# A change to a kernel

A Trainium2 kernel in Tile. Each change is traced through the code before it is run; then its result is given, and at the end why.

## The inputs

From the reference program:

~~~python
kernel_name = 'mk_gnn_ffn_d1_gnn_r8_9b7e7c'
~~~

The reference program's inputs, by name, type and shape:

~~~text
x: float32 [1250, 768]
src: int32 [21250]
dst: int32 [21250]
L0_gnn_W1: float32 [1024, 768]
L0_gnn_att_src1: float32 [8, 128]
L0_gnn_att_dst1: float32 [8, 128]
L0_gnn_b1: float32 [1024]
L0_gnn_W2: float32 [768, 1024]
L0_gnn_att_src2: float32 [1, 768]
L0_gnn_att_dst2: float32 [1, 768]
L0_gnn_b2: float32 [768]
L0_ffn_fc1_w: float32 [384, 768]
L0_ffn_fc1_b: float32 [384]
L0_ffn_fc2_w: float32 [768, 384]
L0_ffn_fc2_b: float32 [768]
L0_ffn_gate_pair: float32 [6, 2, 768]
L0_ffn_atom_in_w: float32 [5, 384, 768]
L0_ffn_atom_in_b: float32 [5, 384]
L0_ffn_atom_out_w: float32 [5, 768, 384]
L0_ffn_atom_out_b: float32 [5, 768]
L0_ffn_balance_bias: float32 [6, 2]
~~~

## The kernel

This version passes the check below. Parts that the changes do not touch are left out, as marked.

~~~python
from contextlib import ExitStack
import numpy as np
import concourse.bacc as bacc
import concourse.bass as bass
import concourse.tile as tile
from concourse import mybir
from concourse._compat import with_exitstack
from concourse.bass_utils import run_bass_kernel_spmd
from concourse.masks import make_identity
F32 = mybir.dt.float32
BF16 = mybir.dt.bfloat16
F16 = mybir.dt.float16
I32 = mybir.dt.int32
U16 = mybir.dt.uint16
AF = mybir.ActivationFunctionType
OP = mybir.AluOpType
AX = mybir.AxisListType
N = 1250
D = 768
E = 21250
H1, C1 = 8, 128
F1 = H1 * C1
HID = 384
NCLS = 6
NATOM = 5
B = 125
NB = N // B
EC = E // B
KD = D // 128
KH = HID // 128
LN_EPS = 1e-5
DEN_EPS = 1e-16
SLOPE = 0.2
CPB = EC // NB
MARGIN = 2
HALF = 64
WINDOWS = (
    (-MARGIN, -(-CPB * HALF // B) + MARGIN), (CPB * HALF // B - MARGIN, CPB + MARGIN)
)
NW = N + 128 - B + 1
ABSENT = 1e30
# ... lines 42 to 67 left out
):
    nc = tc.nc
    def pool(name, bufs=1, space=None, stack=ctx):
        if space is None:
            return stack.enter_context(tc.tile_pool(name=name, bufs=bufs, reuse_waits="tile"))
        return stack.enter_context(tc.tile_pool(name=name, bufs=bufs, space=space))
    const = pool("const")
    big = pool("big")
    dram = pool("dram", space=bass.MemoryType.DRAM)
    psum = pool("psum", space=bass.MemoryType.PSUM)
    mm_pool = [None]
    def ps_mm(name):
        return mm_pool[0].tile([128, 512], F32, tag="mm", name=name)
    def ps_tr(name):
        return psum.tile([128, 512], F32, tag="tr", bufs=2, name=name)
    def load_rows(t, a, eng=None):
        eng = eng or nc.sync
        eng.dma_start(t[:112], a[:112])
        eng.dma_start(t[112:B], a[112:B])
    def store_rows(a, t, eng=None):
        eng = eng or nc.sync
        eng.dma_start(a[:112], t[:112])
        eng.dma_start(a[112:B], t[112:B])
    graph = ExitStack()
    gpool = pool("graph", stack=graph)
    early = ExitStack()
    ep = pool("early", stack=early)
    psum_a = pool("psum_a", bufs=3, space=bass.MemoryType.PSUM, stack=early)
    mm_pool[0] = psum_a
    def ps_count(name):
        return psum_a.tile([128, 3 * 512], F32, tag="count", bufs=1, name=name)
    src_i = ep.tile([B, EC], I32, name="src_i")
    dst_i = ep.tile([B, EC], I32, name="dst_i")
    nc.sync.dma_start(dst_i, dst)
    nc.sync.dma_start(src_i, src)
    first_i = ep.tile([B, NB, CPB], I32, name="first_i")
    last_i = ep.tile([B, NB, CPB], I32, name="last_i")
    def halves_of(r):
        return [
            2 * o + j for o in (-1, 0, 1) for j in range(2)
            if WINDOWS[j][0] <= r - CPB * o < WINDOWS[j][1]
        ]
    def start_of(half):
        return half // 2 * B + half % 2 * HALF
    for t, bounds in (
        (first_i, [start_of(halves_of(r)[0]) for r in range(CPB)]),
# ... lines 114 to 123 left out
    node_i = ep.tile([B, NW], I32, tag="full", bufs=1, name="node_i")
    nc.gpsimd.iota(node_i, pattern=[[1, NW]], base=0, channel_multiplier=0)
    absent = gpool.tile([B, NB, N], BF16, name="absent")
    ct = gpool.tile([B, NB, N], U16, name="ct")
    ones = ep.tile([B, 1], F32, name="ones")
    nc.vector.memset(ones, 1.0)
    big_pos = ep.tile([B, 1], F32, name="big_pos")
    nc.vector.memset(big_pos, ABSENT)
    ident = const.tile([128, 128], F32, name="ident")
    make_identity(nc, ident)
    x_in = {}
    def load_x(b):
        x_in[b] = ep.tile([B, D], F32, tag="x", bufs=2, name=f"x{b}")
        load_rows(x_in[b], x[b * B : (b + 1) * B])
    b1c = const.tile([128, H1], F32, name="b1c")
    nc.sync.dma_start(b1c, b1)
    att = ep.tile([128, H1, 2 * H1], F32, name="att")
    nc.sync.dma_start(att, att1.rearrange("p h t g -> p h (t g)"))
    load_x(0)
    load_x(1)
    src_f = ep.tile([B, EC], F32, name="src_f")
    dst_f = ep.tile([B, EC], F32, name="dst_f")
    outside = ep.tile([B, EC], F32, name="outside")
    n_i = ep.tile([1, 1], I32, name="n_i")
    with tc.high_priority():
        nc.vector.tensor_copy(dst_f, dst_i)
        below = ep.tile([B, EC], F32, name="below")
        n_out = ep.tile([B, 1], F32, name="n_out")
        nc.vector.tensor_tensor(below, dst_f, first_i.rearrange("p b c -> p (b c)"), OP.is_lt)
        nc.vector.tensor_tensor(outside, dst_f, last_i.rearrange("p b c -> p (b c)"), OP.is_ge)
        nc.vector.scalar_tensor_tensor(
            outside, outside, 1.0, below, op0=OP.mult, op1=OP.add, accum_out=n_out
        )
        n_p = ps_tr("n_out_p")
        nc.tensor.matmul(n_p[:1, :1], n_out, ones, start=True, stop=True)
        nc.vector.tensor_copy(n_i, n_p[:1, :1])
        n_val = nc.values_load(n_i[:1, :1], min_val=0, max_val=E)
    nc.vector.tensor_copy(src_f, src_i)
    node = ep.tile([B, NW], F16, name="node")
    nc.vector.tensor_copy(node, node_i)
    def one_hot(name, col, nodes, tag, bufs):
        t = ep.tile([B, nodes.shape[-1]], BF16, tag=tag, bufs=bufs, name=name)
        nc.vector.tensor_scalar(t, nodes, col, None, op0=OP.is_equal)
        return t
    hot = {}
    def hot_chunk(c):
        halves = [h + c // CPB * 2 for h in halves_of(c % CPB)]
        halves = [h for h in halves if 0 <= h < 2 * NB]
        of = one_hot(f"of{c}", src_f[:, c : c + 1], node[:, :N], "of", 11)
        n0 = start_of(halves[0])
        w = start_of(halves[-1]) + HALF - n0
        to = ep.tile([B, 3 * HALF], BF16, tag="to", bufs=12, name=f"to{c}")
        nc.vector.tensor_scalar(
            to[:, :w], node[:, n0 : n0 + w], dst_f[:, c : c + 1], None, op0=OP.is_equal
        )
        return of, to, n0
    def count_block(b):
        p = ps_count(f"count{b}")
        spans = [(max(0, CPB * b + lo), min(EC, CPB * b + hi)) for lo, hi in WINDOWS]
        for i in range(max(hi - lo for lo, hi in WINDOWS)):
            now = [(j, CPB * b + WINDOWS[j][0] + i) for j in range(2)]
            now = [(j, c) for j, c in now if spans[j][0] <= c < spans[j][1]]
            for _, c in now:
                if c not in hot:
                    hot[c] = hot_chunk(c)
            for c0 in range(0, N, 512):
                c1 = min(N, c0 + 512)
                for j, c in now:
                    of, to, n0 = hot[c]
                    o = start_of(2 * b + j) - n0
                    nc.tensor.matmul(
                        p[HALF * j : HALF * (j + 1), c0:c1], to[:, o : o + HALF], of[:, c0:c1],
                        start=(c == spans[j][0]), stop=(c == spans[j][1] - 1),
                    )
        use_count(p[:B, :N], b, f"w{b}")
    def use_count(c, b, name):
        full = ep.tile([B, N], F32, tag="full", bufs=1, name=f"full_{name}")
        act_copy(full, c)
        nc.scalar.activation(absent[:, b], full, AF.Relu, bias=big_pos, scale=-ABSENT)
        transpose_blocks(
            lambda g, m: ct[:, g : g + m, b * B : (b + 1) * B],
            lambda i: full[:, i * B : (i + 1) * B],
            NB, B, B, 4, f"ctp_{name}", act_copy,
        )
    def count_all():
        count = absent.bitcast(U16)
        nc.vector.memset(count, 0)
        with tc.For_i(0, EC, 1) as c:
            cols = ep.tile([B, 2], F32, name="cols")
            for i, t in enumerate((src_f, dst_f)):
                nc.vector.tensor_copy(cols[:, i : i + 1], t[:, bass.ds(c, 1)])
            of = one_hot("g_src", cols[:, 0:1], node[:, :N], "of", 11)
            to = one_hot("g_dst", cols[:, 1:2], node[:, :N], "of", 11)
            for b in range(NB):
                p = ps_count(f"g_count{b}")
                for c0 in range(0, N, 512):
                    c1 = min(N, c0 + 512)
                    nc.tensor.matmul(
                        p[:B, c0:c1], to[:, b * B : (b + 1) * B], of[:, c0:c1], start=True, stop=True
                    )
                nc.vector.tensor_tensor(count[:, b], p[:B, :N], count[:, b], OP.add)
        for b in range(NB):
            use_count(count[:, b], b, f"g{b}")
    def layernorm_stats(mv, t, sp, name):
        st = sp.tile([B, 2, 6], F32, tag="st", bufs=2, name=name)
        for i in range(2):
            nc.vector.bn_stats(st[:, i], t[:, i * 384 : (i + 1) * 384])
        nc.vector.bn_aggr(mv, st)
    def transpose_blocks(dst_of, src_of, n, rows, cols, per, name, evac):
        for g in range(0, n, per):
            m = min(per, n - g)
            p = ps_tr(f"{name}_{g}")
            pv = p[:cols, : m * rows].rearrange("p (c j) -> p c j", c=m)
            for i in range(m):
                nc.tensor.transpose(pv[:, i, :], src_of(g + i), ident[:rows, :rows])
            evac(dst_of(g, m), pv)
    def act_copy(o, i):
        nc.scalar.activation(o, i, AF.Copy)
    vt = [ps_mm(f"vt{g}") for g in range(2)]
    for h in range(H1):
        w1h = ep.tile([128, D], F32, tag="w1h", bufs=2, name=f"w1h{h}")
        nc.sync.dma_start(w1h, w1[h * C1 : (h + 1) * C1])
        for g in range(2):
            nc.tensor.matmul(
                vt[g][: 2 * H1, :384], att[:, h], w1h[:, g * 384 : (g + 1) * 384],
                start=(h == 0), stop=(h == H1 - 1),
            )
    vt_s = ep.tile([2 * H1, D], F32, tag="w1h", bufs=2, name="vt_s")
    for g in range(2):
        act_copy(vt_s[:, g * 384 : (g + 1) * 384], vt[g][: 2 * H1, :384])
    v = ep.tile([128, KD, 2 * H1], F32, name="v")
    transpose_blocks(
        lambda g, m: v[:, g : g + m, :], lambda i: vt_s[:, i * 128 : (i + 1) * 128],
        KD, 2 * H1, 128, KD, "vp", act_copy,
    )
    w1s = big.tile([128, KD, F1], F32, tag="w", name="w1s")
    for g in range(2):
        nc.sync.dma_start(
            w1s[:, :, g * 512 : (g + 1) * 512],
            w1t[:, g * 512 : (g + 1) * 512].rearrange("(k p) f -> p k f", p=128),
        )
    HW = NB * (C1 + 1)
    groups, h1v = [], []
    def new_group():
        t = big.tile([128, 4, HW], F32, tag="g", bufs=2, name=f"g{len(groups)}")
        groups.append(t)
        h1v.append(t[:B].rearrange("p h (b c) -> p h b c", c=C1 + 1))
        nc.gpsimd.memset(h1v[-1][:, :, :, C1 : C1 + 1], 1.0)
    rows4 = big.tile([128, 4, HW], F32, tag="g", bufs=2, name="rows4")
    new_group()
    a1 = const.tile([B, 2, H1, NB], F32, name="a1")
    xt = big.tile([128, KD, N], F32, tag="t", name="xt")
    def norm_block1(b):
        if b + 2 < NB:
            load_x(b + 2)
        xb = x_in.pop(b)
        mv = ep.tile([B, 2], F32, tag="mv", bufs=2, name=f"mv{b}")
        layernorm_stats(mv, xb, ep, f"st{b}")
        rstd = ep.tile([B, 1], F32, tag="rstd", bufs=2, name=f"rstd{b}")
        nc.vector.tensor_scalar(rstd, mv[:, 1:2], LN_EPS, None, op0=OP.add)
        nc.scalar.activation(rstd, rstd, AF.Sqrt)
        nc.vector.reciprocal(rstd, rstd)
        shift = ep.tile([B, 1], F32, tag="shift", bufs=2, name=f"shift{b}")
        nc.vector.scalar_tensor_tensor(shift, mv[:, 0:1], -1.0, rstd, op0=OP.mult, op1=OP.mult)
        nc.scalar.activation(xb, xb, AF.Identity, bias=shift, scale=rstd)
        c = slice(b * B, (b + 1) * B)
        transpose_blocks(
            lambda g, m: xt[:, g : g + m, c], lambda i: xb[:, i * 128 : (i + 1) * 128],
            KD, B, 128, 3, f"xtp{b}", act_copy,
        )
        p = ps_mm(f"a1p{b}")
        for k in range(KD):
            nc.tensor.matmul(
                p[:B, : 2 * H1], xt[:, k, c], v[:, k, :], start=(k == 0), stop=(k == KD - 1)
            )
        act_copy(a1[:, :, :, b], p[:B, : 2 * H1].rearrange("p (t h) -> p t h", t=2))
    def h1_block(g, b):
        p = ps_mm(f"h1p{b}_{g}")
        for k in range(KD):
            nc.tensor.matmul(
                p[:B], xt[:, k, b * B : (b + 1) * B], w1s[:, k, g * 512 : (g + 1) * 512],
                start=(k == 0), stop=(k == KD - 1),
            )
        act_copy(h1v[g][:, :, b, :C1], p[:B].rearrange("p (h c) -> p h c", h=4))
    for b in range(NB):
        norm_block1(b)
    def rows_to_dram(cols, n, name, sp):
        p = ps_tr(f"{name}_p")
        nc.tensor.transpose(p[:n, :B], cols, ident[:B, :B])
        s = sp.tile([80, B], F32, tag="rowst", bufs=2, name=f"{name}_s")
        nc.vector.tensor_copy(s[:n], p[:n, :B])
        d = dram.tile([n, B], F32, name=f"{name}_d")
        nc.sync.dma_start(d, s[:n])
        return d
    def low_high(a_s, shape, name):
        lo = const.tile(shape, F32, name=f"{name}_lo")
        nc.vector.tensor_scalar(lo, a_s, SLOPE, None, op0=OP.mult)
        hi = const.tile(shape, F32, name=f"{name}_hi")
        nc.vector.tensor_scalar(hi, a_s, 1.0 - SLOPE, None, op0=OP.mult)
        return lo, hi
    as1_d = rows_to_dram(a1[:, 0].rearrange("p h b -> p (h b)"), H1 * NB, "as1", ep)
    as1_lo, as1_hi = low_high(a1[:, 0], [B, H1, NB], "as1")
    class Head:
        pass
    def load_source_row(hd, sp, as_d, r0, name, row=None, bufs=2):
        hd.src_row = row
        if row is None:
            hd.src_row = sp.tile([B, N], F32, tag="src_row", bufs=bufs, name=f"srow_{name}")
        nc.sync.dma_start(
            hd.src_row, as_d[r0 : r0 + NB].rearrange("b p -> (b p)").partition_broadcast(B)
        )
        hd.top = sp.tile([B, NB], F32, tag=f"top_{name}", name=f"top_{name}")
    unused = gpool.tile([B, N], BF16, name="unused")
    def top_of_block(hd, b):
        nc.vector.tensor_tensor_reduce(
            out=unused, in0=hd.src_row, in1=absent[:, b], scale=1.0, scalar=-ABSENT,
            op0=OP.subtract, op1=OP.max, accum_out=hd.top[:, b : b + 1],
        )
    def load_destination_rows(hd, sp, a_dst, name, bufs):
        u = sp.tile([B, NB], F32, tag="u", bufs=2, name=f"u_{name}")
        nc.vector.tensor_add(u, hd.top, a_dst)
        nc.vector.scalar_tensor_tensor(u, u, SLOPE, u, op0=OP.mult, op1=OP.max)
        r = sp.tile([B, 2, NB], F32, tag="r", bufs=2, name=f"r_{name}")
        nc.vector.tensor_sub(r[:, 0], a_dst, u)
        nc.vector.scalar_tensor_tensor(r[:, 1], a_dst, SLOPE, u, op0=OP.mult, op1=OP.subtract)
        d = rows_to_dram(r.rearrange("p t b -> p (t b)"), 2 * NB, f"r_{name}", sp)
        hd.rows = sp.tile([B, 2, N], F32, tag="rows", bufs=bufs, name=f"rows_{name}")
        nc.sync.dma_start(
            hd.rows.rearrange("p t n -> p (t n)"), d.rearrange("b p -> (b p)").partition_broadcast(B)
        )
    def weights(o, hd, lo, hi, s, c0, c1):
        nc.vector.scalar_tensor_tensor(
            o, hd.rows[:, 0, c0:c1], hi, hd.rows[:, 1, c0:c1], op0=OP.add, op1=OP.max
        )
        nc.scalar.activation(o, o, AF.Exp, bias=lo, scale=1.0)
        nc.vector.scalar_tensor_tensor(o, o, 1.0, ct[:, s, c0:c1], op0=OP.min, op1=OP.mult)
    heads = [Head() for _ in range(H1)]
    for h in range(4):
        load_source_row(heads[h], gpool, as1_d, h * NB, f"h{h}", rows4[:B, h, :N])
    def first_tops(blocks, hs=range(4)):
        for b in blocks:
            for h in hs:
                top_of_block(heads[h], b)
    for b in range(NB):
        count_block(b)
        h1_block(0, b)
        if b < NB - 1:
            first_tops([b])
    with tc.If(n_val > 0):
        count_all()
        first_tops(range(NB - 1))
    early.close()
    mm_pool[0] = pool("psum_b", bufs=6, space=bass.MemoryType.PSUM)
    attn = ExitStack()
    ap = pool("attn", stack=attn)
    for h in range(2):
        first_tops([NB - 1], [h])
        load_destination_rows(heads[h], ap, a1[:, 1, h], f"h{h}", 2)
    first_tops([NB - 1], [2, 3])
    new_group()
    fill = [lambda b=b: h1_block(1, b) for b in range(NB)]
    for h in (4, 5):
        load_source_row(heads[h], ap, as1_d, h * NB, f"h{h}")
        for b in range(NB):
            top_of_block(heads[h], b)
    for _ in range(5):
        fill.pop(0)()
    tops = []
    for h in (6, 7):
        tops.append(lambda h=h: load_source_row(heads[h], ap, as1_d, h * NB, f"h{h}"))
        tops += [lambda h=h, b=b: top_of_block(heads[h], b) for b in range(NB)]
    PER = 3
    NG = -(-NB // PER)
    def finish_head(h, acc):
        rec = ap.tile([B, NB], F32, tag="rec", bufs=2, name=f"rec{h}")
        avs = []
        for g in range(NG):
            n = min(PER, NB - g * PER)
            avs.append(acc[g][:B, : n * (C1 + 1)].rearrange("p (j c) -> p j c", j=n))
            nc.vector.tensor_scalar(
                rec[:, g * PER : g * PER + n], avs[g][:, :, C1], DEN_EPS, None, op0=OP.add
            )
        nc.vector.reciprocal(rec, rec)
        for g in range(NG):
            n = min(PER, NB - g * PER)
            av = avs[g]
            on = ap.tile([B, PER, C1], F32, tag="on", bufs=3, name=f"on{h}_{g}")
            for j in range(n):
                d = g * PER + j
                nc.scalar.activation(on[:, j], av[:, j, :C1], AF.Copy, scale=rec[:, d : d + 1])
            p = ps_tr(f"h1tp{h}_{g}")
            for j in range(n):
# ... lines 416 to 420 left out
    att2c = const.tile([128, KD, 2], F32, name="att2c")
    nc.sync.dma_start(att2c, att2)
    v2 = const.tile([128, H1, 2], F32, name="v2")
    def fold_att2():
        w2n = big.tile([128, KD, F1], F32, tag="w", name="w2n")
# ... lines 426 to 436 left out
        v2_row = ap.tile([2, F1], F32, name="v2_row")
# ... lines 438 to 446 left out
    for h in range(H1):
        hd = heads[h]
        acc = [ps_mm(f"acc{h}_{g}") for g in range(NG)]
        for s in range(NB):
            pt = ap.tile([B, N], F32, tag="pt", bufs=3, name=f"pt{h}_{s}")
# ... lines 452 to 454 left out
            for d in range(NB):
                g, j = divmod(d, PER)
                nc.tensor.matmul(
                    acc[g][:B, j * (C1 + 1) : (j + 1) * (C1 + 1)],
                    pt[:, d * B : (d + 1) * B], h1v[h // 4][:, h % 4, s, :],
                    start=(s == 0 and j == 0), stop=(s == NB - 1), skip_group_check=True,
                )
            if s == 0 and todo is not None:
                finish_head(*todo)
            if fill and s == 4:
                fill.pop(0)()
                if len(fill) > 3 - h:
                    fill.pop(0)()
        if h + 2 < H1:
            load_destination_rows(heads[h + 2], ap, a1[:, 1, h + 2], f"h{h + 2}", 2)
        if h == 4:
            fold_att2()
        todo = h, acc
    finish_head(*todo)
    attn.close()
    second = ExitStack()
    sp = pool("second", stack=second)
    a2_row = sp.tile([2, N], F32, name="a2_row")
    spans = [(0, 3), (3, 6), (6, 8), (8, 10)]
    p = ps_mm("a2p")
    for h in range(H1):
        for j, (b0, b1) in enumerate(spans):
            nc.tensor.matmul(
                p[32 * j : 32 * j + 2, : (b1 - b0) * B], v2[:, h],
                groups[h // 4][:, h % 4, b0 * B : b1 * B], start=(h == 0), stop=(h == H1 - 1),
            )
    for j, (b0, b1) in enumerate(spans):
        nc.vector.tensor_copy(
            a2_row[:, b0 * B : b1 * B], p[32 * j : 32 * j + 2, : (b1 - b0) * B]
        )
    as2_d = dram.tile([NB, B], F32, name="as2_d")
    nc.sync.dma_start(as2_d.rearrange("b p -> (b p)"), a2_row[0:1].rearrange("o n -> (o n)"))
    a2 = const.tile([B, NB, 2], F32, name="a2")
    p = ps_tr("a2tp")
    for b in range(NB):
        nc.tensor.transpose(
            p[:B, 2 * b : 2 * b + 2], a2_row[:, b * B : (b + 1) * B], ident[:2, :2]
        )
    nc.vector.tensor_copy(a2, p[:B, : 2 * NB].rearrange("p (b t) -> p b t", t=2))
    as2_lo, as2_hi = low_high(a2[:, :, 0], [B, NB], "as2")
    hd = Head()
    load_source_row(hd, sp, as2_d, 0, "l2", bufs=1)
    for b in range(NB):
        top_of_block(hd, b)
    load_destination_rows(hd, sp, a2[:, :, 1], "l2", 1)
    b2r = sp.tile([B, D], F32, name="b2r")
    nc.sync.dma_start(b2r, b2.partition_broadcast(B))
    w2s = big.tile([128, H1, D], F32, tag="w", name="w2s")
    for g in range(2):
        nc.sync.dma_start(
            w2s[:, 4 * g : 4 * g + 4],
            w2t[g * 512 : (g + 1) * 512].rearrange("(k p) f -> p k f", p=128),
        )
    h2 = big.tile([B, NB, D + 1], F32, tag="t", name="h2")
    nc.gpsimd.memset(h2[:, :, D : D + 1], 1.0)
    pt2 = []
    def weights2(q):
        pt2.append(sp.tile([B, NB, 2 * B], F32, tag="pt2", bufs=3, name=f"pt2_{q}"))
        for s in range(NB):
            weights(
                pt2[q][:, s], hd, as2_lo[:, s : s + 1], as2_hi[:, s : s + 1], s,
                2 * q * B, 2 * (q + 1) * B,
            )
    for q in range(3):
        weights2(q)
    for b in range(NB):
        for g in range(2):
            p = ps_mm(f"h2p{b}_{g}")
            for h in range(H1):
                nc.tensor.matmul(
                    p[:B, :384], groups[h // 4][:, h % 4, b * B : (b + 1) * B],
                    w2s[:, h, g * 384 : (g + 1) * 384], start=(h == 0), stop=(h == H1 - 1),
                )
            act_copy(h2[:, b, g * 384 : (g + 1) * 384], p[:B, :384])
    wf = big.tile([128, KD * HID + KH * D], F32, tag="w", name="wf")
    wf1 = wf[:, : KD * HID].rearrange("p (k f) -> p k f", k=KD)
    wf2 = wf[:, KD * HID :].rearrange("p (k f) -> p k f", k=KH)
    nc.sync.dma_start(wf1, fc1t.rearrange("(k p) f -> p k f", p=128))
    nc.sync.dma_start(wf2, fc2t.rearrange("(k p) f -> p k f", p=128))
    x2h = [big.tile([B, NB // 2, D], F32, tag="g", bufs=2, name=f"x2_{i}") for i in range(2)]
    x2 = [x2h[d // (NB // 2)][:, d % (NB // 2)] for d in range(NB)]
    mv2 = const.tile([B, NB, 2], F32, name="mv2")
    rstd2 = const.tile([B, NB], F32, name="rstd2")
    for q in range(NB // 2):
        pt = pt2[q]
        for i in range(2):
            d = 2 * q + i
            xb = sp.tile([B, D], F32, tag="xb", bufs=2, name=f"xb{d}")
            load_rows(xb, x[d * B : (d + 1) * B])
            nc.gpsimd.tensor_add(xb, xb, b2r)
            acc = [ps_mm(f"acc2_{d}_{g}") for g in range(2)]
            for g, (c0, c1) in ((1, (384, D + 1)), (0, (0, 384))):
                for s in range(NB):
                    nc.tensor.matmul(
                        acc[g][:B, : c1 - c0], pt[:, s, i * B : (i + 1) * B], h2[:, s, c0:c1],
                        start=(s == 0), stop=(s == NB - 1),
                    )
            rec = sp.tile([B, 1], F32, tag="rec2", bufs=2, name=f"rec2_{d}")
            nc.vector.tensor_scalar(rec, acc[1][:B, 384:385], DEN_EPS, None, op0=OP.add)
            nc.vector.reciprocal(rec, rec)
            for g in (1, 0):
# ... lines 561 to 574 left out
    fc1c = fp.tile([128, KH], F32, name="fc1c")
    nc.sync.dma_start(fc1c, fc1b)
    fc2br = fp.tile([B, D], F32, name="fc2br")
    nc.sync.dma_start(fc2br, fc2b.partition_broadcast(B))
    gp = fp.tile([NCLS, 2, D], F32, name="gp")
    nc.sync.dma_start(gp, gate_pair)
    cb = fp.tile([NCLS, 2, D], F32, name="cb")
    nc.sync.dma_start(cb, cand_b)
    bal = fp.tile([NCLS, 2], F32, name="bal")
    nc.sync.dma_start(bal, balance)
    cls = fp.tile([NCLS, D], F32, name="cls")
    xt2 = [fp.tile([128, KD, 2, B], F32, tag="xt2", bufs=2, name=f"xt2_{q}") for q in range(NB // 2)]
    def norm_block(d):
        xn = fp.tile([B, D], F32, tag="xn", bufs=2, name=f"xn{d}")
        nc.vector.tensor_scalar(
            xn, x2[d], mv2[:, d, 0:1], rstd2[:, d : d + 1], op0=OP.subtract, op1=OP.mult
        )
        if d == 0:
            nc.vector.tensor_copy(cls, xn[:NCLS])
        transpose_blocks(
            lambda g, m: xt2[d // 2][:, g : g + m, d % 2, :], lambda i: xn[:, i * 128 : (i + 1) * 128],
            KD, B, 128, 3, f"xt2p{d}", lambda o, i: nc.vector.tensor_copy(o, i),
        )
    def ffn_block(q):
        gt = fp.tile([128, KH, 2, B], F32, tag="gt", bufs=2, name=f"gt{q}")
# ... lines 600 to 610 left out
        for i in range(2):
            d = 2 * q + i
            o = fp.tile([B, D], F32, tag="o", bufs=3, name=f"o{d}")
# ... lines 614 to 629 left out
    w_more = big.tile([128, 3, KD * HID], F32, tag="t", name="w_more")
    def load_atom(key, src_t, k):
        i = len(w_slots)
        if 4 <= i < 7:
            t = w_more[:, i - 4]
        else:
            t = fp.tile([128, KD * HID], F32, tag="w_atom", bufs=4, name=f"w_{key[0]}{key[1]}")
        v = t.rearrange("p (k f) -> p k f", k=k)
        nc.sync.dma_start(v, src_t.rearrange("(k p) f -> p k f", p=128))
        w_slots[key] = v
# ... lines 640 to 643 left out
    b_in = fp.tile([128, HID], F32, name="b_in")
    for a in range(4):
        nc.sync.dma_start(b_in[32 * a : 32 * a + 32], atom_in_b[a].partition_broadcast(32))
    b_in4 = fp.tile([32, HID], F32, name="b_in4")
# ... lines 648 to 650 left out
    cls_t = fp.tile([128, KD, 32], F32, name="cls_t")
# ... lines 652 to 656 left out
    sq = fp.tile([NCLS, 3], F32, name="sq")
    cls_out = fp.tile([NCLS, D], F32, name="cls_out")
# ... lines 659 to 666 left out
    gin = fp.tile([NCLS, D], F32, name="gin")
    nc.vector.tensor_scalar(gin, cls, sq[:, 2:3], None, op0=OP.mult)
    logit = fp.tile([NCLS, 2], F32, name="logit")
# ... lines 670 to 675 left out
    lmax = fp.tile([NCLS, 1], F32, name="lmax")
    nc.vector.tensor_reduce(lmax, logit, AX.X, OP.max)
    prob = fp.tile([NCLS, 2], F32, name="prob")
    nc.vector.tensor_scalar(prob, logit, lmax, None, op0=OP.subtract)
    nc.scalar.activation(prob, prob, AF.Exp)
    psm = fp.tile([NCLS, 1], F32, name="psm")
# ... lines 682 to 684 left out
    pick = fp.tile([NCLS, 2], F32, name="pick")
# ... lines 686 to 688 left out
    hid = fp.tile([128, KH, NATOM, 32], F32, name="hid")
    hid_r = fp.tile([128, HID], F32, name="hid_r")
    hid_r4 = fp.tile([32, HID], F32, name="hid_r4")
# ... lines 692 to 704 left out
    for t, p, bias, n, a0 in ((hid_r, hp, b_in, 128, 0), (hid_r4, hp4, b_in4, 32, 4)):
# ... lines 706 to 708 left out
        pv = pt[:, : KH * n].rearrange("p (m j) -> p m j", m=KH)
# ... lines 710 to 714 left out
    routed = fp.tile([128, NATOM, KH, 32], F32, name="routed")
# ... lines 716 to 721 left out
    for r1, r0 in ((0, 3), (1, 4), (2, None)):
# ... lines 723 to 732 left out
    cand = fp.tile([NCLS, 2, D], F32, name="cand")
# ... lines 734 to 741 left out
    nc.vector.scalar_tensor_tensor(
        cls_out, cand[:, 1], pick[:, 1:2], cls_out, op0=OP.mult, op1=OP.add
    )
    nc.sync.dma_start(out[:NCLS], cls_out)
    for q in range(3, NB // 2):
        if q + 1 < NB // 2:
# ... lines 748 to 750 left out
def kernel(x, src, dst, L0_gnn_W1, L0_gnn_att_src1, L0_gnn_att_dst1, L0_gnn_b1, L0_gnn_W2,
           L0_gnn_att_src2, L0_gnn_att_dst2, L0_gnn_b2, L0_ffn_fc1_w, L0_ffn_fc1_b, L0_ffn_fc2_w,
           L0_ffn_fc2_b, L0_ffn_gate_pair, L0_ffn_atom_in_w, L0_ffn_atom_in_b, L0_ffn_atom_out_w,
           L0_ffn_atom_out_b, L0_ffn_balance_bias):
    a = np.asarray
    def chunks(v):
        v = a(v)
        v = v.reshape(*v.shape[:-1], -1, 128)
        return np.moveaxis(v, -1, 0)
    out_b = a(L0_ffn_atom_out_b)
    att1 = np.zeros((C1, H1, 2, H1), np.float32)
    for h in range(H1):
        att1[:, h, 0, h] = a(L0_gnn_att_src1)[h]
        att1[:, h, 1, h] = a(L0_gnn_att_dst1)[h]
    ins = {
        "x": a(x),
        "src": a(src).reshape(EC, B).T,
        "dst": a(dst).reshape(EC, B).T,
        "w1": a(L0_gnn_W1),
        "w1t": a(L0_gnn_W1).T,
        "att1": att1,
        "b1": chunks(L0_gnn_b1),
        "w2t": a(L0_gnn_W2).T,
        "w2": a(L0_gnn_W2),
        "att2": np.stack(
            [chunks(a(L0_gnn_att_src2).reshape(-1)), chunks(a(L0_gnn_att_dst2).reshape(-1))], axis=2
        ),
# ... lines 778 to 791 left out
    for name, v in ins.items():
        v = np.ascontiguousarray(v)
        arrays[f"in_{name}"] = v
        args.append(
            nc.dram_tensor(f"in_{name}", v.shape, mybir.dt.from_np(v.dtype), kind="ExternalInput").ap()
        )
    args.append(nc.dram_tensor("out_0", (N, D), F32, kind="ExternalOutput").ap())
# ... lines 799 to 803 left out
~~~

## The check

Each version is built for the chip and then run in the instruction-level simulator with its race detector on. The run must end, and the outputs must be finite and agree with the reference within bounds. A version can fail by a data race, a semaphore race, a deadlock, NaN or inf, wrong values, a read of memory that it has not written, or a refusal by the build. The simulator fills memory that was never written with NaN and refuses most reads of bytes that still belong to an earlier tile. Tile gives a tile its slot at its first write; tiles of one tag take their slots in the order in which the code first writes them, while other ready work may be reordered; a deadlock over slots is found when the kernel is built. The race detector takes semaphore waits and drains, with what follows from them, as order. Queue order serves between TensorE's matmuls and transposes, except in the row-tile case below; on another engine it does not order a compute instruction's write after an earlier compute instruction's read, whatever the distance. It also counts as data races, when nothing orders them, two engines on one PSUM bank and 32-partition quadrant, reads included; two matmuls from different row tiles of one tiling mode into one bank and quadrant; and two Pool instructions in which different Q7 cores both read or both write the same 16 partitions, the cores being counted from each operand's start partition. A wait on an engine's compute instruction covers its earlier compute instructions. Most reads of SBUF or PSUM bytes last written under another tensor's name are refused, padding included.

## Change 1, to the kernel above

~~~diff
--- before.py
+++ after.py
@@ -100,6 +100,25 @@
     dst_i = ep.tile([B, EC], I32, name="dst_i")
     nc.sync.dma_start(dst_i, dst)
     nc.sync.dma_start(src_i, src)
+    HW = NB * (C1 + 1)
+    x6 = big.tile([128, 4 * HW], F32, tag="gb", name="x6")
+    x_in = [x6[:B, b * D : (b + 1) * D] for b in range(6)]
+    x_in += [None] * 4
+    def load_x(b):
+        if b >= 6:
+            x_in[b] = ep.tile([128, N], F32, tag="xs", bufs=2, name=f"x{b}")[:B, :D]
+        load_rows(x_in[b], x[b * B : (b + 1) * B])
+    for b in range(4):
+        load_x(b)
+    att = ep.tile([128, H1, 32], F32, name="att")
+    nc.sync.dma_start(att, att1)
+    w1n = big.tile([128, H1, D], F32, tag="w", name="w1n")
+    for i in range(2):
+        nc.sync.dma_start(
+            w1n[:, 4 * i : 4 * i + 4], w1[i * 512 : (i + 1) * 512].rearrange("(h p) d -> p h d", p=128)
+        )
+    for b in range(4, 8):
+        load_x(b)
     first_i = ep.tile([B, NB, CPB], I32, name="first_i")
     last_i = ep.tile([B, NB, CPB], I32, name="last_i")
     def halves_of(r):
@@ -131,23 +150,15 @@
     nc.vector.memset(big_pos, ABSENT)
     ident = const.tile([128, 128], F32, name="ident")
     make_identity(nc, ident)
-    x_in = {}
-    def load_x(b):
-        x_in[b] = ep.tile([B, D], F32, tag="x", bufs=2, name=f"x{b}")
-        load_rows(x_in[b], x[b * B : (b + 1) * B])
     b1c = const.tile([128, H1], F32, name="b1c")
     nc.sync.dma_start(b1c, b1)
-    att = ep.tile([128, H1, 2 * H1], F32, name="att")
-    nc.sync.dma_start(att, att1.rearrange("p h t g -> p h (t g)"))
-    load_x(0)
-    load_x(1)
     src_f = ep.tile([B, EC], F32, name="src_f")
     dst_f = ep.tile([B, EC], F32, name="dst_f")
     outside = ep.tile([B, EC], F32, name="outside")
     n_i = ep.tile([1, 1], I32, name="n_i")
     with tc.high_priority():
         nc.vector.tensor_copy(dst_f, dst_i)
-        below = ep.tile([B, EC], F32, name="below")
+        below = ep.tile([B, EC], F32, tag="edge", name="below")
         n_out = ep.tile([B, 1], F32, name="n_out")
         nc.vector.tensor_tensor(below, dst_f, first_i.rearrange("p b c -> p (b c)"), OP.is_lt)
         nc.vector.tensor_tensor(outside, dst_f, last_i.rearrange("p b c -> p (b c)"), OP.is_ge)
@@ -161,6 +172,8 @@
     nc.vector.tensor_copy(src_f, src_i)
     node = ep.tile([B, NW], F16, name="node")
     nc.vector.tensor_copy(node, node_i)
+    minus_dst = ep.tile([B, EC], F32, tag="edge", name="minus_dst")
+    nc.vector.tensor_scalar(minus_dst, dst_f, -1.0, None, op0=OP.mult)
     def one_hot(name, col, nodes, tag, bufs):
         t = ep.tile([B, nodes.shape[-1]], BF16, tag=tag, bufs=bufs, name=name)
         nc.vector.tensor_scalar(t, nodes, col, None, op0=OP.is_equal)
@@ -169,13 +182,15 @@
     def hot_chunk(c):
         halves = [h + c // CPB * 2 for h in halves_of(c % CPB)]
         halves = [h for h in halves if 0 <= h < 2 * NB]
-        of = one_hot(f"of{c}", src_f[:, c : c + 1], node[:, :N], "of", 11)
+        of = one_hot(f"of{c}", src_f[:, c : c + 1], node[:, :N], "of", 10)
         n0 = start_of(halves[0])
         w = start_of(halves[-1]) + HALF - n0
-        to = ep.tile([B, 3 * HALF], BF16, tag="to", bufs=12, name=f"to{c}")
-        nc.vector.tensor_scalar(
-            to[:, :w], node[:, n0 : n0 + w], dst_f[:, c : c + 1], None, op0=OP.is_equal
-        )
+        to = ep.tile([B, 3 * HALF], BF16, tag="to", bufs=11, name=f"to{c}")
+        away = ep.tile([B, 3 * HALF], F16, tag="away", bufs=2, name=f"away{c}")
+        nc.scalar.activation(
+            away[:, :w], node[:, n0 : n0 + w], AF.Abs, bias=minus_dst[:, c : c + 1], scale=1.0
+        )
+        nc.scalar.activation(to[:, :w], away[:, :w], AF.Relu, bias=ones, scale=-1.0)
         return of, to, n0
     def count_block(b):
         p = ps_count(f"count{b}")
@@ -212,8 +227,8 @@
             cols = ep.tile([B, 2], F32, name="cols")
             for i, t in enumerate((src_f, dst_f)):
                 nc.vector.tensor_copy(cols[:, i : i + 1], t[:, bass.ds(c, 1)])
-            of = one_hot("g_src", cols[:, 0:1], node[:, :N], "of", 11)
-            to = one_hot("g_dst", cols[:, 1:2], node[:, :N], "of", 11)
+            of = one_hot("g_src", cols[:, 0:1], node[:, :N], "of", 10)
+            to = one_hot("g_dst", cols[:, 1:2], node[:, :N], "of", 10)
             for b in range(NB):
                 p = ps_count(f"g_count{b}")
                 for c0 in range(0, N, 512):
@@ -239,64 +254,68 @@
             evac(dst_of(g, m), pv)
     def act_copy(o, i):
         nc.scalar.activation(o, i, AF.Copy)
+    xt = big.tile([128, KD, N], F32, tag="t", name="xt")
+    def norm_blocks(blocks):
+        n = len(blocks)
+        mv = ep.tile([B, n, 2], F32, tag="mv", bufs=2, name=f"mv{blocks[0]}")
+        for i, b in enumerate(blocks):
+            layernorm_stats(mv[:, i], x_in[b], ep, f"st{b}")
+        rstd = ep.tile([B, n], F32, tag="rstd", bufs=2, name=f"rstd{blocks[0]}")
+        nc.vector.tensor_scalar(rstd, mv[:, :, 1], LN_EPS, None, op0=OP.add)
+        nc.scalar.activation(rstd, rstd, AF.Sqrt)
+        nc.vector.reciprocal(rstd, rstd)
+        shift = ep.tile([B, n], F32, tag="shift", bufs=2, name=f"shift{blocks[0]}")
+        nc.vector.scalar_tensor_tensor(shift, mv[:, :, 0], -1.0, rstd, op0=OP.mult, op1=OP.mult)
+        for i, b in enumerate(blocks):
+            xb = x_in[b]
+            nc.scalar.activation(
+                xb, xb, AF.Identity, bias=shift[:, i : i + 1], scale=rstd[:, i : i + 1]
+            )
+            transpose_blocks(
+                lambda g, m: xt[:, g : g + m, b * B : (b + 1) * B],
+                lambda i: xb[:, i * 128 : (i + 1) * 128],
+                KD, B, 128, 3, f"xtp{b}", act_copy,
+            )
+    count_block(0)
+    norm_blocks(range(4))
+    for b in range(8, NB):
+        load_x(b)
     vt = [ps_mm(f"vt{g}") for g in range(2)]
-    for h in range(H1):
-        w1h = ep.tile([128, D], F32, tag="w1h", bufs=2, name=f"w1h{h}")
-        nc.sync.dma_start(w1h, w1[h * C1 : (h + 1) * C1])
-        for g in range(2):
+    for g in range(2):
+        for h in range(H1):
+            j = h % 4
             nc.tensor.matmul(
-                vt[g][: 2 * H1, :384], att[:, h], w1h[:, g * 384 : (g + 1) * 384],
-                start=(h == 0), stop=(h == H1 - 1),
-            )
-    vt_s = ep.tile([2 * H1, D], F32, tag="w1h", bufs=2, name="vt_s")
+                vt[g][32 * j : 32 * j + 32, :384], att[:, h], w1n[:, h, g * 384 : (g + 1) * 384],
+                start=(h < 4), stop=(h >= 4),
+            )
+    vt_s = ep.tile([128, D], F32, name="vt_s")
     for g in range(2):
-        act_copy(vt_s[:, g * 384 : (g + 1) * 384], vt[g][: 2 * H1, :384])
-    v = ep.tile([128, KD, 2 * H1], F32, name="v")
-    transpose_blocks(
-        lambda g, m: v[:, g : g + m, :], lambda i: vt_s[:, i * 128 : (i + 1) * 128],
-        KD, 2 * H1, 128, KD, "vp", act_copy,
-    )
+        act_copy(vt_s[:, g * 384 : (g + 1) * 384], vt[g][:, :384])
+    pick_head = ep.tile([128, 32], F32, name="pick_head")
+    nc.vector.tensor_add(pick_head, ident[:, 0:32], ident[:, 32:64])
+    for j in (2, 3):
+        nc.vector.tensor_add(pick_head, pick_head, ident[:, 32 * j : 32 * j + 32])
+    v = ep.tile([128, KD, 32], F32, name="v")
+    p = ps_tr("vp")
+    for k in range(KD):
+        nc.tensor.matmul(
+            p[:, 32 * k : 32 * k + 32], vt_s[:, k * 128 : (k + 1) * 128], pick_head,
+            start=True, stop=True,
+        )
+    act_copy(v, p[:, : 32 * KD].rearrange("p (k j) -> p k j", k=KD))
     w1s = big.tile([128, KD, F1], F32, tag="w", name="w1s")
     for g in range(2):
         nc.sync.dma_start(
             w1s[:, :, g * 512 : (g + 1) * 512],
             w1t[:, g * 512 : (g + 1) * 512].rearrange("(k p) f -> p k f", p=128),
         )
-    HW = NB * (C1 + 1)
     groups, h1v = [], []
     def new_group():
-        t = big.tile([128, 4, HW], F32, tag="g", bufs=2, name=f"g{len(groups)}")
+        t = big.tile([128, 4, HW], F32, tag="ga" if not groups else "gb", name=f"g{len(groups)}")
         groups.append(t)
         h1v.append(t[:B].rearrange("p h (b c) -> p h b c", c=C1 + 1))
         nc.gpsimd.memset(h1v[-1][:, :, :, C1 : C1 + 1], 1.0)
-    rows4 = big.tile([128, 4, HW], F32, tag="g", bufs=2, name="rows4")
     new_group()
-    a1 = const.tile([B, 2, H1, NB], F32, name="a1")
-    xt = big.tile([128, KD, N], F32, tag="t", name="xt")
-    def norm_block1(b):
-        if b + 2 < NB:
-            load_x(b + 2)
-        xb = x_in.pop(b)
-        mv = ep.tile([B, 2], F32, tag="mv", bufs=2, name=f"mv{b}")
-        layernorm_stats(mv, xb, ep, f"st{b}")
-        rstd = ep.tile([B, 1], F32, tag="rstd", bufs=2, name=f"rstd{b}")
-        nc.vector.tensor_scalar(rstd, mv[:, 1:2], LN_EPS, None, op0=OP.add)
-        nc.scalar.activation(rstd, rstd, AF.Sqrt)
-        nc.vector.reciprocal(rstd, rstd)
-        shift = ep.tile([B, 1], F32, tag="shift", bufs=2, name=f"shift{b}")
-        nc.vector.scalar_tensor_tensor(shift, mv[:, 0:1], -1.0, rstd, op0=OP.mult, op1=OP.mult)
-        nc.scalar.activation(xb, xb, AF.Identity, bias=shift, scale=rstd)
-        c = slice(b * B, (b + 1) * B)
-        transpose_blocks(
-            lambda g, m: xt[:, g : g + m, c], lambda i: xb[:, i * 128 : (i + 1) * 128],
-            KD, B, 128, 3, f"xtp{b}", act_copy,
-        )
-        p = ps_mm(f"a1p{b}")
-        for k in range(KD):
-            nc.tensor.matmul(
-                p[:B, : 2 * H1], xt[:, k, c], v[:, k, :], start=(k == 0), stop=(k == KD - 1)
-            )
-        act_copy(a1[:, :, :, b], p[:B, : 2 * H1].rearrange("p (t h) -> p t h", t=2))
     def h1_block(g, b):
         p = ps_mm(f"h1p{b}_{g}")
         for k in range(KD):
@@ -305,12 +324,41 @@
                 start=(k == 0), stop=(k == KD - 1),
             )
         act_copy(h1v[g][:, :, b, :C1], p[:B].rearrange("p (h c) -> p h c", h=4))
-    for b in range(NB):
-        norm_block1(b)
+    count_block(1)
+    norm_blocks(range(4, 8))
+    norm_blocks(range(8, NB))
+    spans = [(0, 3), (3, 6), (6, 8), (8, 10)]
+    p = ps_mm("a1p")
+    for k in range(KD):
+        for j, (b0, b1) in enumerate(spans):
+            nc.tensor.matmul(
+                p[32 * j : 32 * j + 32, : (b1 - b0) * B], v[:, k], xt[:, k, b0 * B : b1 * B],
+                start=(k == 0), stop=(k == KD - 1),
+            )
+    a1_row = ep.tile([128, 3 * B], F32, name="a1_row")
+    act_copy(a1_row[:64], p[:64, : 3 * B])
+    act_copy(a1_row[64:, : 2 * B], p[64:, : 2 * B])
+    as1_d = dram.tile([H1, N], F32, name="as1_d")
+    for j, (b0, b1) in enumerate(spans):
+        nc.sync.dma_start(
+            as1_d[:, b0 * B : b1 * B], a1_row[32 * j : 32 * j + H1, : (b1 - b0) * B]
+        )
+    p = ps_tr("a1tp")
+    a1 = const.tile([B, 2, H1, NB], F32, name="a1")
+    for i in range(3):
+        n = 128 if i < 2 else 64
+        nc.tensor.transpose(
+            p[:B, 128 * i : 128 * i + n], a1_row[:n, i * B : (i + 1) * B], ident[:n, :n]
+        )
+        pv = p[:B, 128 * i : 128 * i + n].rearrange("p (j c) -> p j c", c=32)[:, :, : 2 * H1]
+        pv = pv.rearrange("p j (t h) -> p t h j", t=2)
+        nc.vector.tensor_copy(a1[:, :, :, i : i + 4 : 3], pv[:, :, :, :2])
+        if i < 2:
+            nc.vector.tensor_copy(a1[:, :, :, 6 + i : 9 + i : 2], pv[:, :, :, 2:])
     def rows_to_dram(cols, n, name, sp):
         p = ps_tr(f"{name}_p")
         nc.tensor.transpose(p[:n, :B], cols, ident[:B, :B])
-        s = sp.tile([80, B], F32, tag="rowst", bufs=2, name=f"{name}_s")
+        s = sp.tile([2 * NB, B], F32, tag="rowst", bufs=2, name=f"{name}_s")
         nc.vector.tensor_copy(s[:n], p[:n, :B])
         d = dram.tile([n, B], F32, name=f"{name}_d")
         nc.sync.dma_start(d, s[:n])
@@ -321,18 +369,18 @@
         hi = const.tile(shape, F32, name=f"{name}_hi")
         nc.vector.tensor_scalar(hi, a_s, 1.0 - SLOPE, None, op0=OP.mult)
         return lo, hi
-    as1_d = rows_to_dram(a1[:, 0].rearrange("p h b -> p (h b)"), H1 * NB, "as1", ep)
     as1_lo, as1_hi = low_high(a1[:, 0], [B, H1, NB], "as1")
     class Head:
         pass
-    def load_source_row(hd, sp, as_d, r0, name, row=None, bufs=2):
-        hd.src_row = row
-        if row is None:
-            hd.src_row = sp.tile([B, N], F32, tag="src_row", bufs=bufs, name=f"srow_{name}")
-        nc.sync.dma_start(
-            hd.src_row, as_d[r0 : r0 + NB].rearrange("b p -> (b p)").partition_broadcast(B)
-        )
-        hd.top = sp.tile([B, NB], F32, tag=f"top_{name}", name=f"top_{name}")
+    tops_of = []
+    def load_source_row(hd, sp, row, name, to=None, tag="src_row", bufs=2):
+        if to is None:
+            to = sp.tile([128, N], F32, tag=tag, bufs=bufs, name=f"srow_{name}")
+        nc.sync.dma_start(to, row.partition_broadcast(128))
+        hd.src_row = to[:B]
+    for h in range(H1 + 1):
+        top_tile = const.tile([B, NB], F32, name=f"top{h}")
+        tops_of.append(top_tile)
     unused = gpool.tile([B, N], BF16, name="unused")
     def top_of_block(hd, b):
         nc.vector.tensor_tensor_reduce(
@@ -347,10 +395,11 @@
         nc.vector.tensor_sub(r[:, 0], a_dst, u)
         nc.vector.scalar_tensor_tensor(r[:, 1], a_dst, SLOPE, u, op0=OP.mult, op1=OP.subtract)
         d = rows_to_dram(r.rearrange("p t b -> p (t b)"), 2 * NB, f"r_{name}", sp)
-        hd.rows = sp.tile([B, 2, N], F32, tag="rows", bufs=bufs, name=f"rows_{name}")
+        t = sp.tile([128, 2, N], F32, tag="rows", bufs=bufs, name=f"rows_{name}")
         nc.sync.dma_start(
-            hd.rows.rearrange("p t n -> p (t n)"), d.rearrange("b p -> (b p)").partition_broadcast(B)
-        )
+            t.rearrange("p t n -> p (t n)"), d.rearrange("b p -> (b p)").partition_broadcast(128)
+        )
+        hd.rows = t[:B]
     def weights(o, hd, lo, hi, s, c0, c1):
         nc.vector.scalar_tensor_tensor(
             o, hd.rows[:, 0, c0:c1], hi, hd.rows[:, 1, c0:c1], op0=OP.add, op1=OP.max
@@ -358,39 +407,48 @@
         nc.scalar.activation(o, o, AF.Exp, bias=lo, scale=1.0)
         nc.vector.scalar_tensor_tensor(o, o, 1.0, ct[:, s, c0:c1], op0=OP.min, op1=OP.mult)
     heads = [Head() for _ in range(H1)]
-    for h in range(4):
-        load_source_row(heads[h], gpool, as1_d, h * NB, f"h{h}", rows4[:B, h, :N])
-    def first_tops(blocks, hs=range(4)):
+    for h in range(H1):
+        heads[h].top = tops_of[h]
+    rows4 = big.tile([128, 4, HW], F32, tag="gb", name="rows4")
+    EARLY = 5
+    for h in range(EARLY):
+        load_source_row(
+            heads[h], ep, as1_d[h], f"h{h}", rows4[:, h, :N] if h < 4 else None, tag="xs"
+        )
+    def first_tops(blocks, hs=range(EARLY)):
         for b in blocks:
             for h in hs:
                 top_of_block(heads[h], b)
-    for b in range(NB):
+    behind = {4: (0, 1), 5: (2, 3), 6: (4,), 7: (5,), 8: (6,), 9: (7, 8)}
+    for b in range(2, NB):
         count_block(b)
+        if b == 2:
+            h1_block(0, 0)
+            h1_block(0, 1)
         h1_block(0, b)
-        if b < NB - 1:
-            first_tops([b])
+        first_tops(behind.get(b, ()))
     with tc.If(n_val > 0):
         count_all()
         first_tops(range(NB - 1))
+    for h in range(EARLY):
+        first_tops([NB - 1], [h])
     early.close()
     mm_pool[0] = pool("psum_b", bufs=6, space=bass.MemoryType.PSUM)
     attn = ExitStack()
     ap = pool("attn", stack=attn)
     for h in range(2):
-        first_tops([NB - 1], [h])
         load_destination_rows(heads[h], ap, a1[:, 1, h], f"h{h}", 2)
-    first_tops([NB - 1], [2, 3])
     new_group()
     fill = [lambda b=b: h1_block(1, b) for b in range(NB)]
-    for h in (4, 5):
-        load_source_row(heads[h], ap, as1_d, h * NB, f"h{h}")
+    for h in range(EARLY, EARLY + 1):
+        load_source_row(heads[h], ap, as1_d[h], f"h{h}")
         for b in range(NB):
             top_of_block(heads[h], b)
     for _ in range(5):
         fill.pop(0)()
     tops = []
-    for h in (6, 7):
-        tops.append(lambda h=h: load_source_row(heads[h], ap, as1_d, h * NB, f"h{h}"))
+    for h in range(EARLY + 1, H1):
+        tops.append(lambda h=h: load_source_row(heads[h], ap, as1_d[h], f"h{h}"))
         tops += [lambda h=h, b=b: top_of_block(heads[h], b) for b in range(NB)]
     PER = 3
     NG = -(-NB // PER)
@@ -474,8 +532,7 @@
     attn.close()
     second = ExitStack()
     sp = pool("second", stack=second)
-    a2_row = sp.tile([2, N], F32, name="a2_row")
-    spans = [(0, 3), (3, 6), (6, 8), (8, 10)]
+    a2_row = sp.tile([2, N], F32, tag="src_row", bufs=1, name="a2_row")
     p = ps_mm("a2p")
     for h in range(H1):
         for j, (b0, b1) in enumerate(spans):
@@ -487,8 +544,8 @@
         nc.vector.tensor_copy(
             a2_row[:, b0 * B : b1 * B], p[32 * j : 32 * j + 2, : (b1 - b0) * B]
         )
-    as2_d = dram.tile([NB, B], F32, name="as2_d")
-    nc.sync.dma_start(as2_d.rearrange("b p -> (b p)"), a2_row[0:1].rearrange("o n -> (o n)"))
+    as2_d = dram.tile([1, N], F32, name="as2_d")
+    nc.sync.dma_start(as2_d, a2_row[0:1])
     a2 = const.tile([B, NB, 2], F32, name="a2")
     p = ps_tr("a2tp")
     for b in range(NB):
@@ -498,7 +555,8 @@
     nc.vector.tensor_copy(a2, p[:B, : 2 * NB].rearrange("p (b t) -> p b t", t=2))
     as2_lo, as2_hi = low_high(a2[:, :, 0], [B, NB], "as2")
     hd = Head()
-    load_source_row(hd, sp, as2_d, 0, "l2", bufs=1)
+    hd.top = tops_of[H1]
+    load_source_row(hd, sp, as2_d[0], "l2", bufs=1)
     for b in range(NB):
         top_of_block(hd, b)
     load_destination_rows(hd, sp, a2[:, :, 1], "l2", 1)
@@ -536,7 +594,7 @@
     wf2 = wf[:, KD * HID :].rearrange("p (k f) -> p k f", k=KH)
     nc.sync.dma_start(wf1, fc1t.rearrange("(k p) f -> p k f", p=128))
     nc.sync.dma_start(wf2, fc2t.rearrange("(k p) f -> p k f", p=128))
-    x2h = [big.tile([B, NB // 2, D], F32, tag="g", bufs=2, name=f"x2_{i}") for i in range(2)]
+    x2h = [big.tile([B, NB // 2, D], F32, tag=t, name=f"x2_{t}") for t in ("ga", "gb")]
     x2 = [x2h[d // (NB // 2)][:, d % (NB // 2)] for d in range(NB)]
     mv2 = const.tile([B, NB, 2], F32, name="mv2")
     rstd2 = const.tile([B, NB], F32, name="rstd2")
@@ -758,10 +816,10 @@
         v = v.reshape(*v.shape[:-1], -1, 128)
         return np.moveaxis(v, -1, 0)
     out_b = a(L0_ffn_atom_out_b)
-    att1 = np.zeros((C1, H1, 2, H1), np.float32)
+    att1 = np.zeros((C1, H1, 32), np.float32)
     for h in range(H1):
-        att1[:, h, 0, h] = a(L0_gnn_att_src1)[h]
-        att1[:, h, 1, h] = a(L0_gnn_att_dst1)[h]
+        att1[:, h, h] = a(L0_gnn_att_src1)[h]
+        att1[:, h, H1 + h] = a(L0_gnn_att_dst1)[h]
     ins = {
         "x": a(x),
         "src": a(src).reshape(EC, B).T,
~~~

### Trace

1. Hunks in order.
- `x6` (big, new tag "gb") holds x blocks 0-5; blocks 6-9 go to tag "xs" (ep, bufs=2, [128, N] f32); `att` grows to [128, 8, 32]; `w1n` joins tag "w".
- Old `load_x`, `att` and tag "x" removed; `below` gets tag "edge".
- `minus_dst` added in tag "edge".
- `hot_chunk`: "of" 11 to 10 slots, "to" 12 to 11; `to` is built on ScalarE through `away`.
- `count_all`: "of" 10.
- `norm_blocks` replaces `norm_block1`; `count_block(0)` moves up; `vt` uses four column tiles; `v` comes from a `pick_head` matmul; tag "g" splits into "ga" and "gb".
- `a1p`, `a1_row`, `as1_d` [8, N], `a1tp`, strided copies into `a1`.
- "rowst" shrinks to 20 rows; source rows on 128 partitions; `top` tiles move to const.
- `rows` on 128 partitions.
- `rows4` in "gb"; head 4's row in "xs"; tops delayed by `behind`.
- `a2_row` joins "src_row", bufs=1; `as2_d` [1, N].
- `x2h` in "ga"/"gb"; host `att1` reshaped.

2. Slots of "of". CPB=17, WINDOWS=((-2,11),(6,19)). In block b trip i uses chunks 17b-2+i and 17b+6+i. Offsets 6..10 are made at trips 0..4 and reused at trips 8..12; offsets 15..18 are kept for block b+1, trips 0..3. Write order for a middle block: 6,7,8 (trips 0-2), 9 (trip 3), then pairs 2,10 | 3,11 | 4,12 | 5,13, then 14,15,16,17,18. Does a write need a slot held by a tile whose reader depends on it?
- Trip 0: four carried plus 6: 5 live. Trips 1-3: stays 5.
- Trip 4: 6,7,8,9,2,10: 6. Trip 5: 6-10,3,11: 7. Trips 6, 7: 7.
- Trip 8: 6-10,14: 6. Trips 9-12: 7-10,15 and so on, 5 each.
The peak is 7. With a strict rotation of ten, tile 6 is first of the list; the eleventh is 12 (order 6,7,8,9,2,10,3,11,4,12 gives ten; the eleventh is 5 at trip 7), while 6 is last read at trip 8. A strict rotation would lock. The passing code with eleven has 13 (trip 7, twelfth) reusing 6's slot under the same assumption, which would lock as well, so slots come from a free pool. Seven fits in 10 and 11. `count_all` needs two.

3. One-hot on ScalarE. `Abs(node + minus_dst)` is an integer below 2048, exact in F16; `Relu(1 - away)` gives 1 at equality, 0 otherwise. `bias=ones` and `minus_dst[:, c:c+1]` are [125,1] f32. Only `[:, :w]` is written and read in `away`. The Trainium skill, "ScalarE: Activation LUTs", lists abs and relu as filler in every table set. In "edge" (one slot) `below` is last read by the `scalar_tensor_tensor` before `minus_dst` is written, and nothing later reads it.

4. Tag "xs", two slots. x6 and x7 are written up front. `load_x(8)`, `load_x(9)` are coded after `norm_blocks(range(4))` and need the slots freed by `norm_blocks(range(4, 8))`, coded later. Is there a cycle? Those norms need x4-x7, "mv"/"rstd"/"shift" second slots, "st" and "tr". In "st" and "tr" the tiles written earlier (`vp`, `ctp_w1`) depend on `w1n`, `att`, `ident`, none on x8. The `w1s` load, coded after the x8 load, is other ready work and is first read by `h1_block`. No cycle is visible, given that the waiting DMA is placed late by the scheduler. Head 4's row takes a slot after x8 is transposed.

5. Tags "gb", "w". `x6` is read last by the block 5 transposes; then `rows4`, last read at `first_tops([NB - 1], [h])`; then group 1; then `x2_gb`, after the `h2p` matmuls. 6·768=4608 ≤ 5160 columns. `w1n` frees after the `vt` matmuls, then `w1s`.

6. `vt`. Head h writes partitions 32j..32j+31, j=h%4; h<4 starts, h≥4 adds. The Trainium skill, "PSUM — Partial Sum Buffer", says a start clears bits only in the quadrants written and that column tiles may share a bank. All four use row tile 0 (K=128). All 128 partitions are written before `act_copy`. `pick_head[p, c]` is 1 at p%32==c, so `v[d, c]` sums four quadrants: column c<8 source head c, 8..15 destination, 16..31 zero. The `vp` matmuls are single, disjoint columns up to 192.

7. `a1p`. Per k, quadrant j gets widths 375, 375, 250, 250, one group per quadrant. The copies read `p[:64, :375]` and `p[64:, :250]`, exactly the written area. `as1_d` reads rows 32j..32j+7, covering nodes 0..1249. The transpose at i=2 reads `a1_row[:64, 250:375]`, written; i=0,1 read columns below 250.

8. Copies into `a1`. i=0: `0:4:3` gives blocks 0,3; `6:9:2` gives 6,8. i=1: 1,4 and `7:10:2` gives 7,9. i=2: `2:6:3` gives 2,5. These match spans starting 0,3,6,8; all ten blocks are written. VectorE reads of the `a1tp` bank between transposes are ordered by Tile's same-bank tracking.

9. Tiling modes in `a1tp`. The third transpose has K=64 at row tile 0, the first two K=128, all in one bank and starting at row 0. These are not different row tiles of one mode.

10. Tops. `behind` covers 0..8, each at b later than its `count_block`; block 9 follows the `If`. `absent[:, 0]`, `[:, 1]` come from the early calls. Head 4's row in ep is last read before `early.close()`. Tops sit in const. The left-out loop lines pop `tops`, now 22 entries for heads 6, 7 as before.

11. `a2_row` and `srow_l2` share one slot: readers of `a2_row` (DMA to `as2_d`, `a2tp` transposes) do not depend on `srow_l2`; its load follows them. Equal row size, 5000 B.

12. PSUM: tr 2, mm 3, count 3 = 8 banks. `vt` holds two mm slots and frees them before `a1p`.

13. SBUF per partition, early phase. big: w 24576, ga+gb 41280, t 30760, unchanged from two "g" slots. Growth in ep, bytes: xs 10000 − x 6144 = +3856; att +512; `vt_s` 3072 − w1h 6144 = −3072; of −2500; to −384; away +768; pick_head +128; v +384; a1_row +1500; rowst −1000; edge 0. Net about +200, plus nine tops of 40 B against four moved, and slightly larger mv/rstd/shift. Rough total: big 96.6 K, graph 52.5 K, ep about 52 K, const 2-3 K, near 204,000 B against about 212,000. It fits. The phase of pool `second` shrinks by `a2_row`.

14. Left-out lines: parts of finish_head, of fold_att2, of the attention loop body and of kernel's input handling are not printed; uses of `spans`, `HW` or `att1` there are not guessed.

15. Weighing. No certain fault was found in indices, bytes or banks. Remaining risks are build-side: the x8/x9 loads waiting on "xs" slots, and operand checks on column-tiled fp32 matmuls at partition 96, which `a2p` already exercises and the start-partition rule permits. The riskiest new access is the read of `a1_row`, closed by `n = 128 if i < 2 else 64`. The version is expected to pass.

Verdict before the run: it passes the check (chance of passing: 66 in 100).

### Result

The version passed the check.

## Why change 1 passed

A near version failed with a data race:

~~~text
PsumBankConflict: PSUM bank conflict (core 0): PE WRITE(a1tp_814) and the earlier PE WRITE(a1tp_814) both use PSUM bank 0, partitions 0-31, and nothing orders them: the earlier instruction is PE instruction #601 and engine PE is only synchronized with PE instructions through #597. PSUM collision: two Tensor Engine matmuls from different row tiles (stationary operands at SBUF partitions 0 and 32, tiling mode 32x128) write the same PSUM bank quadrant (partitions 0-124 and 0-124) without ordering. The PE array runs different row tiles of one tiling mode concurrently; on trn2 this is NRT error 1004 (PSUM_COLLISION) at 4 or more fp32 columns per matmul and silently wrong sums at 1-2 columns.
[cut]
~~~

From that version to this one:

~~~diff
--- before.py
+++ after.py
@@ -345,17 +345,15 @@
         )
     p = ps_tr("a1tp")
-    for j, (b0, b1) in enumerate(spans):
-        q = slice(32 * j, 32 * j + 32)
-        for b in range(b0, b1):
-            nc.tensor.transpose(
-                p[:B, 32 * b : 32 * b + 32], a1_row[q, (b - b0) * B : (b - b0 + 1) * B], ident[q, q]
-            )
     a1 = const.tile([B, 2, H1, NB], F32, name="a1")
-    nc.vector.tensor_copy(
-        a1,
-        p[:B, : 32 * NB].rearrange("p (b j) -> p b j", b=NB)[:, :, : 2 * H1].rearrange(
-            "p b (t h) -> p t h b", t=2
-        ),
-    )
+    for i in range(3):
+        n = 128 if i < 2 else 64
+        nc.tensor.transpose(
+            p[:B, 128 * i : 128 * i + n], a1_row[:n, i * B : (i + 1) * B], ident[:n, :n]
+        )
+        pv = p[:B, 128 * i : 128 * i + n].rearrange("p (j c) -> p j c", c=32)[:, :, : 2 * H1]
+        pv = pv.rearrange("p j (t h) -> p t h j", t=2)
+        nc.vector.tensor_copy(a1[:, :, :, i : i + 4 : 3], pv[:, :, :, :2])
+        if i < 2:
+            nc.vector.tensor_copy(a1[:, :, :, 6 + i : 9 + i : 2], pv[:, :, :, 2:])
     def rows_to_dram(cols, n, name, sp):
         p = ps_tr(f"{name}_p")
~~~

The most fragile place was the set of transposes into `a1tp`, one `ps_tr` tile of [128, 512] fp32, which is one bank. The rule comes from the message and from the Trainium skill, "PSUM — Partial Sum Buffer", which agree: TensorE writes from different row tiles of one tiling mode into one bank and quadrant are not ordered by the queue.

The near version transposed `a1_row[q, ...]` with `ident[q, q]`, `q = slice(32 * j, 32 * j + 32)`. Its operands started at partitions 0, 32, 64 and 96, and every output went to `p[:B, ...]`. The message names this: "stationary operands at SBUF partitions 0 and 32, tiling mode 32x128", both writing partitions 0-124 of bank 0. The pair is likely a transpose of span 0 and the first one of span 1.

Here the operands are `a1_row[:n, ...]` and `ident[:n, :n]`. All three transposes start at partition 0, so no second row tile exists. `n = 128 if i < 2 else 64` keeps the third off `a1_row[64:, 250:375]`, which nothing writes.

The original kernel's `a2tp` transposes also share a bank; `a2_row` and `ident[:2, :2]` start at partition 0, which protected them. On the chip: not run.

The trace in hindsight. Step 9 decided it: all three `a1tp` transposes start at partition 0. Step 15 ranked the `a1_row` read as riskiest; the near failure was the bank conflict.

False: step 2, "the eleventh is 12": in the order it lists, chunk 12 is tenth and chunk 5 eleventh, as its own bracket says. Its "twelfth" for chunk 13 and its "5 live" at trip 0 stand.

False: step 13, "ep about 52 K": the printed tiles of `ep` add up to nearly 60 K, so its total is near 211,000 B, much closer to its limit of about 212,000. Its "rowst −1000" stands, because `rows_to_dram` is no longer called with `ep` and both 500 B slots leave that pool; so does its net of about +200.

Step 2's free pool was an inference; step 4's late DMA placement a guess; step 10's `tops` popping rested on left-out lines. The pass settles the "xs" deadlock and space doubts.

To carry over. When several transposes or matmuls write one PSUM bank and quadrant, check the start partition of each one's SBUF operands: slices starting at different 32-partition offsets in one tiling mode are different row tiles, and queue order does not separate them.
